# A change to a kernel

A Trainium2 kernel in raw Bass. Each change is traced through the code before it is run; then its result is given, and at the end why.

## The inputs

The reference program's inputs, by name, type and shape:

~~~text
x: float32 [3125, 64]
src: int32 [100000]
dst: int32 [100000]
edge_attr_128: float32 [100000, 128]
edge_attr_64: float32 [100000, 64]
edge_type_32: int32 [100000]
L0_gnn_relation_weight: float32 [32, 64, 64]
L0_gnn_res_w1: float32 [64, 64]
L0_gnn_res_w2: float32 [64, 64]
L2_gnn_W_f: float32 [256, 64]
L2_gnn_b_f: float32 [64]
L2_gnn_W_s: float32 [256, 64]
L2_gnn_b_s: float32 [64]
L3_gnn_W1l: float32 [64, 320]
L3_gnn_b1l: float32 [320]
L3_gnn_W1r: float32 [64, 320]
L3_gnn_b1r: float32 [320]
L3_gnn_att1: float32 [5, 64]
L3_gnn_bias1: float32 [64]
L3_gnn_W2l: float32 [64, 320]
L3_gnn_b2l: float32 [320]
L3_gnn_W2r: float32 [64, 320]
L3_gnn_b2r: float32 [320]
L3_gnn_att2: float32 [5, 64]
L3_gnn_bias2: float32 [64]
L3_gnn_Wfc: float32 [64, 64]
L3_gnn_bfc: float32 [64]
~~~

## The kernel

This version passes the check below. Parts that the changes do not touch are left out, as marked.

~~~python
from contextlib import ExitStack, contextmanager
import concourse.bass as bass
from concourse import mybir
P = 128
N, D = 3125, 64
E = 100000
R = 32
H = 5
HD = H * D
DE = 128
NB = N // 125
NR = P * NB
# ... lines 13 to 17 left out
K = 28
NCH = J // K
CE = 128
CS = 2 * CE
CH = EP // CS
# ... lines 23 to 27 left out
S = NT * TS
# ... lines 29 to 31 left out
EG = 4
CW = P * EG
NC = EP // CW
WN = NB
# ... lines 36 to 39 left out
U = 6
FP = 16
assert LS >= NC + NWIN + 1 and LS % (2 * U) == 0 and NC % 2 == 0
WR = 42
ZC = D + 2
ZH = H * ZC
TR = ZH + D
KC = 12
# ... lines 48 to 51 left out
CR, CQ = 112, J // 112
PN, BP = 4, 8
NP = 1568
# ... lines 55 to 63 left out
class Chain:
    def __init__(self, eng, sem):
        self.eng, self.sem, self.n, self.turn = eng, sem, 0, None
    def count(self):
        return self.n if self.turn is None else self.turn + self.n
    def mark(self, ins):
        self.n += 1
        ins.then_inc(self.sem, 1)
        return self.count()
    def wait(self, at=None):
        self.eng.wait_ge(self.sem, self.count() if at is None else at)
    def link(self, ins):
        self.mark(ins)
        self.wait()
    def begin(self, i, each):
        self.before, self.each, self.turn = self.n, each, i * each
    def end(self, turns):
        assert self.n - self.before == self.each, (self.n - self.before, self.each)
        self.n = self.before + self.each * turns
        self.turn = None
class Space:
# ... lines 85 to 89 left out
    def ps(self, name, shape, dt=f32):
        return self.ctx.enter_context(self.nc.psum_tensor(self.own(name), shape, dt))
    def sem(self, name):
        self.sems.append(self.ctx.enter_context(self.nc.semaphore(self.own(name))))
        return self.sems[-1]
# ... lines 95 to 112 left out
def setup(nc, g, a):
# ... lines 114 to 124 left out
    with phase(nc) as s:
# ... lines 126 to 137 left out
        rows = s.sem("rows")
        zeroed, zeros = s.sem("zeroed"), s.sem("zeros_stored")
        zerof = s.sb("zerof", [P, D])
        with nc.Block() as block:
# ... lines 142 to 166 left out
            def _(v):
# ... lines 168 to 186 left out
                v.wait_ge(rows, 1)
# ... lines 188 to 197 left out
            def _(pe):
# ... lines 199 to 201 left out
                pe.matmul(psR[:, 1, 0:P], ones[:, :], diag[:, 1, :], start=True, stop=True).then_inc(rows, 1)
def gather_columns(pool, table, width, index, stage, buf, c, i, k, done, staged):
    c.link(pool.tensor_copy(stage[:, k, :], index[:, bass.ds((i * 2 + k) * K, K)]))
    pool.sem_inc(staged, 1)
    for j in range(K):
        pool.indirect_dma_start(buf[:, k, j, 0:width] if width == buf.shape[3] else buf[:, k, j, D:2 * D], None,
                                table, bass.IndirectOffsetOnAxis(stage[:, k, j:j + 1], 0)).then_inc(done[k], 16)
def first_tables(nc, g, a):
    g.hpST, g.same = g.pairs.sb("hpST", [P, J], i32), g.pairs.sb("same", [P, NP])
# ... lines 211 to 213 left out
    PT = NP // CR
    with phase(nc) as t:
        w = t.sb("relw", [P, R * D])
        xT = t.sb("xT", [P, 2, P])
        stage = t.sb("stage", [P, 2, R, 2 * D])
# ... lines 219 to 226 left out
        last, last_i = t.sb("last", [CR, CQ]), t.sb("last_i", [CR, CQ], i32)
        upto, pair_i, pair = t.sb("upto", [CR, J]), t.sb("pair_i", [CR, PT + 1], i32), t.sb("pair", [CR, PT + 1])
        column, same = t.sb("column", [CR, PT + 1]), t.sb("same_p", [CR, PT])
# ... lines 230 to 236 left out
        first_i, first = t.sb("first_i", [CH // 7, 7], i32), t.sb("first", [CH // 7, 7])
        ones, iotaI = t.sb("ones", [P, P]), t.sb("iotaI", [P, P], i32)
        diag = t.sb("diag", [CH // 7, 7, CH // 7])
        win, begin = t.sb("win", [P, CH]), t.sb("begin", [P, CH])
# ... lines 241 to 243 left out
        before = t.sb("before", [P, max(SQ, PT) + 1, J], bf16)
# ... lines 245 to 254 left out
        with nc.Block() as block:
            @block.sync
            def _(sp):
# ... lines 258 to 273 left out
                sp.dma_start(g.pair_same.rearrange("(p t) -> p t", p=CR), same[:, :]).then_inc(place_out, 16)
                sp.dma_start(g.pair_group.rearrange("(p t) -> p t", p=CR), pgroup_i[:, :]).then_inc(place_out, 16)
                sp.wait_ge(place_out, 32)
                sp.dma_start(g.same[:, :], g.pair_same.partition_broadcast(P)).then_inc(place_in, 16)
# ... lines 278 to 285 left out
            def _(pool):
# ... lines 287 to 298 left out
                for q in range(SQ):
                    for n, name in enumerate(("src", "dst")):
                        pool.indirect_dma_start(raw[:, n, q, :], None, a[name].rearrange("(c e) -> c e", e=CS),
                                                bass.IndirectOffsetOnAxis(chG_i[:, q:q + 1], 0)).then_inc(got_rows, 16)
                pool.wait_ge(keys_out, 16)
                pool.wait_ge(chosen, 1)
                for t in range(PT):
                    pool.indirect_dma_start(keys[:, t, :], None, g.key_rows,
                                            bass.IndirectOffsetOnAxis(column_i[:, t:t + 1], 0)).then_inc(got_keys, 16)
# ... lines 308 to 312 left out
            def _(pe):
                for b in range(NB):
# ... lines 315 to 319 left out
                    for h in range(2):
                        if b >= 1:
                            pe.wait_ge(half_out[h], b)
                        for q in range(2):
                            end = pe.matmul(psH[:, h, q * 512:(q + 1) * 512], xT[:, b % 2, :],
                                            w[:, (2 * h + q) * 512:(2 * h + q + 1) * 512], start=True, stop=True)
                        end.then_inc(half_made[h], 1)
                    if b == 1:
                        pe.wait_ge(wide, 1)
                        for q in range(7):
                            at = (q % 4) * (CH // 7)
                            end = pe.matmul(psX[:, q // 4, at:at + CH // 7], ones[0:CH // 7, :], diag[:, q, :],
                                            start=True, stop=True)
                        end.then_inc(spread, 1)
                pe.wait_ge(hidden, 1)
                pe.wait_ge(cols, 1)
                for q in range(CQ):
                    end = pe.transpose(psX[:, q // 4, (q % 4) * CR:(q % 4 + 1) * CR], hps[:, q, :], g.ident[0:CR, 0:CR])
                end.then_inc(turned, 1)
# ... lines 339 to 349 left out
            def _(act):
# ... lines 351 to 362 left out
                for b in range(NB):
# ... lines 364 to 372 left out
                    act.dma_start(g.hpx[0:NR * R, :].rearrange("(p b r) c -> p b (r c)", b=NB, r=R)[:, b, :],
                                  stage[:, b % 2].rearrange("p r c -> p (r c)")).then_inc(hpx_out[b % 2], 16)
# ... lines 375 to 379 left out
            def _(v):
# ... lines 381 to 397 left out
                c.link(v.tensor_copy(last[:, :], dst_i[:, :, CE - 1]))
# ... lines 399 to 409 left out
                c.link(v.tensor_tensor(begin[:, :], begin[:, :], win[:, :], ALU.add))
                def chunks(out, bounds, at, rows, n):
                    c.link(v.tensor_tensor(before[0:rows, 0:n, 0:CH], bounds[0:rows, :].unsqueeze(1).to_broadcast([rows, n, CH]),
                                           at[:, :].unsqueeze(2).to_broadcast([rows, n, CH]), ALU.is_le))
                    c.link(v.tensor_reduce(out[:, :], before[0:rows, 0:n, 0:CH], X, ALU.add))
                    c.link(v.tensor_scalar(out[:, :], out[:, :], -1.0, None, ALU.add))
                chunks(chG, begin, stepG, SP, SQ)
# ... lines 417 to 425 left out
                c.mark(v.tensor_tensor(same[:, :], column[:, 1:PT + 1], column[:, 0:PT], ALU.is_equal))
# ... lines 427 to 429 left out
                chunks(chR, begin, stepR, SP, SQ + 1)
# ... lines 431 to 451 left out
                c.link(v.tensor_copy(g.pair_base[:, :], g.pair_rel[:, 0:NP:BP]))
                rel = g.pair_rel[:, :].rearrange("o (b i) -> o b i", i=BP)
                c.mark(v.tensor_tensor(rel, rel, g.pair_base[:, :].unsqueeze(2).to_broadcast([1, NP // BP, BP]), ALU.subtract))
                v.wait_ge(keys_in, 1)
                c.link(v.tensor_tensor(keys[:, :, :], keys[:, :, :], pgroup[:, :].unsqueeze(2).to_broadcast([CR, PT, CE]), ALU.subtract))
# ... lines 457 to 459 left out
                for q in range(CQ):
                    c.mark(v.tensor_copy(g.hpST[:, q:J:CQ], psX[:, q // 4, (q % 4) * CR:(q % 4 + 1) * CR]))
# ... lines 462 to 468 left out
class Tiles:
    GS = 4
    NG = (TS + GS - 1) // GS
    RING = 3
    FIRST = 3
    UNITS = (slice(0, FIRST * GS), slice(FIRST * GS, TS))
    WIDE = TS - FIRST * GS
    def __init__(self, nc, g, s, tiles):
        self.nc, self.g, self.tiles = nc, g, tiles
        self.cols = s.sb("cols", [P, 2, 2, self.WIDE, 2], bf16)
        self.hot = s.sb("hot", [P, 2, 2 * self.WIDE, P, 2], bf16)
        self.tile = s.sb("tile", [P, tiles, NB, TC], bf16)
        self.numbers, self.unit = s.sb("lane_numbers", [P, 2, P], bf16), s.sb("unit", [P, P], bf16)
        self.half = s.sb("half_lane", [P, 2])
# ... lines 483 to 493 stand in the diff
        v.tensor_tensor(self.hot[:, k], self.cols[:, k].rearrange("p w s e -> p (w s) e").unsqueeze(2).to_broadcast([P, 2 * self.WIDE, P, 2]),
                        self.iota[:, :, :].unsqueeze(1).to_broadcast([P, 2 * self.WIDE, P, 2]), ALU.is_equal
                        ).then_inc(self.hot_made[k], 1)
    def dve_begin(self, c, v, lane):
        half = self.half
# ... lines 499 to 503 left out
        v.tensor_copy(self.unit[:, :], self.g.ident[:, :]).then_inc(self.rows_made, 1)
        c.link(v.memset(self.cols[:, :, :, :, :], -1.0))
        v.wait_ge(self.spread, 2)
    def pe_begin(self, pe):
        pe.wait_ge(self.rows_made, 3)
# ... lines 509 to 516 stand in the diff
            pe.wait_ge(self.hot_made[k], tile + 1)
        pe.wait_ge(self.moved, tile * NG + n + 1)
        for j in range(min(GS, TS - n * GS)):
            st = n * GS + j - self.UNITS[k].start
            for e in range(2):
# ... lines 522 to 530 stand in the diff
        act.sem_inc(self.moved, self.RING)
        for k in range(self.tiles):
            act.sem_inc(self.stored[k], 16)
    def move(self, act, i, r, n):
# ... lines 535 to 541 stand in the diff
        tile = i * self.tiles + r
        sp.wait_ge(self.moved, tile * self.NG + (self.NG + self.RING))
        at = bass.ds(tile * P, P) if not isinstance(tile, int) else slice(tile * P, (tile + 1) * P)
        sp.dma_start(self.g.adj[at, :], self.tile[:, r].rearrange("p a c -> p (a c)")).then_inc(self.stored[r], 16)
    def sp_end(self, sp, turns):
        for r in range(self.tiles):
            sp.wait_ge(self.stored[r], (turns + 1) * 16)
def relation_rows(nc, g, a):
    M = NP // BP // NCH
    PC, W = M * BP, BP * CE
    LAST = NCH // 2 - 1
    TB = 3
    UNIT_AT = {0: (0, 1), 3: (1, 0), 5: (1, 1), 7: (2, 0), 10: (2, 1), 12: (3, 0)}
    parts_at = [[divmod(q, Tiles.NG) for q in range(TB * Tiles.NG * n // (2 * M), TB * Tiles.NG * (n + 1) // (2 * M))]
                for n in range(2 * M)]
    assert M * BP * NCH == NP and TB * (NCH // 2) == NT and TB * Tiles.NG % Tiles.RING == 0
    with phase(nc) as s:
        stage, rows = s.sb("stage_i", [P, 2, K], i32), s.sb("rows_s", [P, 2, K, 2 * D])
        locs, near = s.sb("pair_loc", [P, 2, PC * CE], u8), s.sb("near", [P, 2, W], bf16)
        hot, window = s.sb("pair_hot", [P, 2, W]), s.sb("window", [P, 2, BP, D])
        run, same = s.sb("pair_run", [P, 2, PC, D]), s.sb("same_c", [P, 2, PC])
        lane_i, lane = s.sb("lane_i", [P, 1], i32), s.sb("lane", [P, 1])
        psP = s.ps("psP", [P, 2, BP * D])
# ... lines 565 to 572 stand in the diff
        blocks = g.hpx[0:NR * R, :].rearrange("(n r) c -> r n c", r=PN * R)
        with nc.Block() as block:
            @block.sync
            def _(sp):
                for k in range(2):
                    sp.sem_inc(run_out[k], 16)
                def load_locs(x, k):
                    sp.dma_start(locs[:, k, :], g.pair_locs.rearrange("p e -> (p e)")[bass.ds(x * (PC * CE), PC * CE)].partition_broadcast(P)
                                 ).then_inc(locs_in[k], 16)
                def store_runs(x, k):
                    sp.wait_ge(chained, x * PC + (PC + 17))
                    sp.dma_start(g.dst_runs[:, bass.ds(x * PC, PC), :], run[:, k]).then_inc(run_out[k], 16)
                def turn(i, first, last):
                    for k in range(2):
                        x = i * 2 + k
                        base = nc.values_load_multi_w_load_instructions(
                            g.pair_base[0:1, bass.ds(x * M, M)], engines=[mybir.EngineType.SP], min_val=0, max_val=NR // PN - BP,
                            skip_runtime_bounds_check_because="bounded where the table is made")[1]
                        for m in range(M):
                            n = k * M + m
                            sp.wait_ge(paired, batch(i, n) + 1)
                            sp.dma_start(window[:, n % 2], blocks[:, bass.ds(base[m], BP), 0:D]).then_inc(window_in[n % 2], 16)
                            if m == 2:
                                if not (last and k == 1):
                                    sp.wait_ge(hot_ready, x * M + 1)
                                    load_locs(x + 1, 1 - k)
                            if n == 2 and not first:
                                tiles.store(sp, i - 1, 2)
                            if n == 7:
                                tiles.store(sp, i, 0)
                            if n == 12:
                                tiles.store(sp, i, 1)
                            if m == 4 and not (first and k == 0):
                                store_runs(x - 1, 1 - k)
                load_locs(0, 0)
                turn(0, True, False)
                with sp.Fori(1, LAST) as i:
                    turn(i, False, False)
                turn(LAST, False, True)
                store_runs(NCH - 1, 1)
                tiles.store(sp, LAST, 2)
                tiles.sp_end(sp, NCH // 2)
                for k in range(2):
# ... lines 616 to 630 stand in the diff
                pe.sem_inc(paired, 2)
                with pe.Fori(0, NCH // 2) as i:
                    for n in range(2 * M):
                        k, m = divmod(n, M)
                        rel = nc.values_load_multi_w_load_instructions(
                            g.pair_rel[0:1, bass.ds(batch(i, n) * BP, BP)], engines=[mybir.EngineType.PE], min_val=0, max_val=BP - 1,
# ... lines 637 to 644 stand in the diff
                        last.then_inc(paired, 1)
                        for r, part in parts_at[n]:
                            tiles.products(pe, i, r, part)
            @block.scalar
            def _(act):
                for k in range(2):
# ... lines 651 to 656 stand in the diff
                    if m == 0:
                        act.wait_ge(locs_in[k], i * 16 + 16)
                    act.wait_ge(paired, batch(i, n) + 1)
# ... lines 660 to 666 stand in the diff
                            pair_hots(i, n + 1)
                        elif not last:
# ... lines 669 to 685 stand in the diff
            @block.vector
            def _(v):
                c = Chain(v, dve_c)
                v.sem_inc(chained, 16)
                v.wait_ge(numbered, 1)
                v.tensor_copy(lane[:, :], lane_i[:, :]).then_inc(laned, 1)
                v.wait_ge(laned, 1)
                v.memset(run[:, 1, PC - 1, :], 0.0).then_inc(chained, 1)
                tiles.dve_begin(c, v, lane)
                tiles.one_hots(c, v, 0, 0)
                def runs(i, n):
                    k, m = divmod(n, M)
                    if m == 0:
                        v.tensor_copy(same[:, k, :], g.same[:, bass.ds((i * 2 + k) * PC, PC)]).then_inc(told, 1)
                        v.wait_ge(told, i * 2 + k + 1)
                        v.wait_ge(run_out[k], i * 16 + 16)
                    v.wait_ge(paired, batch(i, n) + 3)
                    for j in range(BP):
                        at = m * BP + j
                        v.wait_ge(chained, batch(i, n) * BP + (j + 17))
                        v.scalar_tensor_tensor(run[:, k, at, :], run[:, k, at - 1, :] if at else run[:, 1 - k, PC - 1, :],
                                               same[:, k, at:at + 1], psP[:, n % 2, j * D:(j + 1) * D], ALU.mult,
                                               ALU.add).then_inc(chained, 1)
                def turn(i, last):
                    for n in range(2 * M):
                        runs(i, n)
                        if n in UNIT_AT and not (last and UNIT_AT[n][0] == TB):
                            r, half = UNIT_AT[n]
                            tiles.one_hots(c, v, i * TB + r, half)
                before = c.n
                with v.Fori(0, LAST) as i:
                    c.begin(i, len(UNIT_AT))
# ... lines 718 to 721 left out
                c.end(LAST)
                turn(LAST, True)
def relation_scores(nc, g):
    B, HK = 4, K // 2
    TURNS = NCH // B
    with phase(nc) as s:
        dst_z, ef, t = (s.sb(n, [P, B, K, D]) for n in ("dst_z", "ef", "t_z"))
        sc, sj, rows = s.sb("sc", [P, B, K]), s.sb("sj", [P, J]), s.sb("score_r", [CR, CQ, CE])
        psS = s.ps("psS", [P, 2, 512])
# ... lines 731 to 736 left out
        psC, psE = s.ps("psC", [P, 512]), s.ps("psE", [P, 512])
        hot, counted = ([s.sem(f"{n}{k}") for k in range(2)] for n in ("hot", "counted"))
        made, dve, degrees, total, before, sq, sqd = (
            s.sem(n) for n in ("made", "dve", "degrees", "total", "before", "sq", "sqd"))
# ... lines 741 to 751 left out
        with nc.Block() as block:
            @block.sync
            def _(sp):
                with sp.Fori(0, TURNS) as i:
                    for k in range(B):
# ... lines 757 to 760 left out
                        sp.dma_start(t[:, k].rearrange("p j c -> p (j c)"), g.t_rows[:, bass.ds(x * (K * D), K * D)]).then_inc(t_in[k], 16)
                        load_dst(sp, mybir.EngineType.SP, x, k, 0)
                sp.wait_ge(moved, 1)
                sp.dma_start(g.score_rows[0].rearrange("(q r e) -> r q e", q=CQ, e=CE), rows[:, :, :]).then_inc(stored, 16)
# ... lines 765 to 778 left out
            def _(act):
                for k in range(B):
                    load_dst(act, mybir.EngineType.Activation, k, k, HK)
                def turn(i, last):
                    for k in range(B):
                        x = i * B + k
                        act.wait_ge(summed, x + (B + 1))
                        act.activation(ef[:, k], ef[:, k], ACT.Tanh).then_inc(tanh, 1)
                        if not last:
                            load_dst(act, mybir.EngineType.Activation, x + B, k, HK)
                with act.Fori(0, TURNS - 1) as i:
# ... lines 790 to 794 left out
            def _(v):
# ... lines 796 to 805 left out
                def count(i, k):
                    x, h = i * B + k, k % 2
                    v.wait_ge(counted[h], i * (B // 2) + (k // 2 + 1))
                    c.mark(v.tensor_copy(cols[:, h, 0, :], dstP[:, bass.ds(x * K, K)]))
                    c.link(v.tensor_copy(cols[:, h, 1, :], dstB[:, bass.ds(x * K, K)]))
                    v.tensor_tensor(hotP[:, h], cols[:, h, 0, :].unsqueeze(2).to_broadcast([P, K, P]),
                                    iotaB[:, :].unsqueeze(1).to_broadcast([P, K, P]), ALU.is_equal).then_inc(hot[h], 1)
                    v.tensor_tensor(hotB[:, h], cols[:, h, 1, :].unsqueeze(2).to_broadcast([P, K, NB]),
                                    iotaB[:, 0:NB].unsqueeze(1).to_broadcast([P, K, NB]), ALU.is_equal).then_inc(hot[h], 1)
# ... lines 815 to 827 left out
                def turn(i, last):
                    for k in range(B):
                        if k + 1 < B:
                            add(i, k + 1)
                        elif not last:
                            add(i + 1, 0)
                        count(i, k)
                        reduce(i, k)
# ... lines 836 to 845 left out
                for h in range(2):
                    v.wait_ge(turned, h + 1)
                    lo, hi = (0, 4) if h == 0 else (4, CQ)
                    end = v.tensor_copy(rows[:, lo:hi, :], psS[0:CR, h, 0:(hi - lo) * CE].rearrange("r (q e) -> r q e", e=CE))
                end.then_inc(moved, 1)
                deg, cum, tot, start, has = (w[:, n, :] for n in range(5))
                t1, q, cross, end, t2 = (w[:, n, :] for n in range(5, 10))
# ... lines 853 to 887 left out
            def _(pe):
                for h in range(2):
                    pe.sem_inc(counted[h], 1)
                pe.wait_ge(made, 4)
                pe.matmul(psC[:, 0:NB], zero[:, :], zero[:, 0:NB], start=True, stop=False, skip_group_check=True)
                with pe.Fori(0, NCH // 2) as i:
                    for h in range(2):
                        pe.wait_ge(hot[h], i * 2 + 2)
# ... lines 896 to 898 left out
                        last.then_inc(counted[h], 1)
                pe.matmul(psC[:, 0:NB], zero[:, :], zero[:, 0:NB], start=False, stop=True,
                          skip_group_check=True).then_inc(degrees, 1)
                pe.wait_ge(scored, NCH)
                for q in range(CQ):
                    end = pe.transpose(psS[0:CR, q // 4, (q % 4) * CE:(q % 4 + 1) * CE], sj[:, q * CR:(q + 1) * CR], g.ident[:, :])
                    if q in (3, CQ - 1):
                        end.then_inc(turned, 1)
# ... lines 907 to 909 left out
def carry_over(nc, g, s, heads, first, last, out, combine):
# ... lines 911 to 914 left out
    ps = s.ps("ps_carry", [P, 2, P])
    pt = s.ps("ps_carried", [P, 2, D])
    ready, turned, scanned, back, chain = (s.sem(f"carry_{n}") for n in ("ready", "turned", "scanned", "back", "chain"))
    with nc.Block() as block:
# ... lines 919 to 936 left out
        def _(pe):
            pe.transpose(ps[0:heads, 0, :], last, g.ident[:, :])
            pe.transpose(ps[0:heads, 1, :], first, g.ident[:, :]).then_inc(turned, 1)
# ... lines 940 to 943 left out
    for stage, combine in (("max", ALU.max), ("sum", ALU.add)):
# ... lines 945 to 1002 left out
def scan_columns(v, out, data, prev, cont, first, last):
    for f in range(first, last):
        end = v.tensor_tensor_scan(out[:, :, f], cont, data[:, :, f], prev[:, f:f + 1], ALU.mult, ALU.add)
# ... lines 1006 to 1035 left out
    def turn(self, act, i, k):
        act.wait_ge(self.scanned, i * 2 + k + 3)
        act.wait_ge(self.free[k], i + 1)
        act.activation(self.run[:, k], self.sums[:, k].rearrange("p c j -> p j c"), ACT.Copy).then_inc(self.ready, 1)
# ... lines 1040 to 1051 left out
def weighted_sums(nc, g):
    with phase(nc) as s:
        rows, ws = s.sb("rows", [P, 2, K, D]), s.sb("ws", [P, 2, K])
        sums = Sums(g, s, [s.pool_sem(g, k) for k in range(2)])
        flags = s.ps("flags_w", [P, 2, 512])
        got = [s.sem(f"got{k}") for k in range(2)]
        dve_c, weighted, relaid, firsts = s.sem("dve_c"), s.sem("weighted"), s.sem("relaid"), s.sem("firsts")
        zero, zeroed, zeros = s.sb("zero_rows", [P, (EP + NR) * D // P // 16]), s.sem("zeroed"), s.sem("zeros_stored")
        with nc.Block() as block:
            @block.sync
            def _(sp):
                with sp.Fori(0, NCH // 2) as i:
                    for k in range(2):
                        sp.wait_ge(relaid, i * 2 + k + 1)
                        sp.dma_start(rows[:, k].rearrange("p j c -> p (j c)"),
                                     g.x_src[0:EP, :].rearrange("(p j) c -> p (j c)", p=P)[:, bass.ds((i * 2 + k) * (K * D), K * D)]
                                     ).then_inc(got[k], 16)
            @block.vector
            def _(v):
                c = Chain(v, dve_c)
                sums.dve_begin(c, v)
                def weigh(i, k):
                    c.link(v.tensor_copy(ws[:, k, :], g.score[:, 0, bass.ds((i * 2 + k) * K, K)]))
                    v.wait_ge(got[k], i * 16 + 16)
# ... lines 1076 to 1091 left out
                def turn(i, last):
                    weigh(i, 1)
                    scan(i, 0)
                    if not last:
                        weigh(i + 1, 0)
                    scan(i, 1)
# ... lines 1098 to 1109 left out
            def _(act):
# ... lines 1111 to 1117 left out
                def relay(i, k):
# ... lines 1119 to 1123 left out
                    act.activation(sums.msg[:, k], rows[:, k].rearrange("p j c -> p c j"), ACT.Copy).then_inc(relaid, 1)
                def turn(i, last):
                    relay(i, 1)
                    sums.turn(act, i, 0)
                    if not last:
                        relay(i + 1, 0)
                    sums.turn(act, i, 1)
# ... lines 1131 to 1139 left out
class NodeSums:
# ... lines 1141 to 1147 left out
    def ends(self, pool, lo, hi):
        for b in range(lo, hi):
            pool.indirect_dma_start(self.out[:, b, :], None, self.g.scanned,
                                    bass.IndirectOffsetOnAxis(self.g.idxEnd[:, b:b + 1], 0)).then_inc(self.got_e, 16)
    def carries(self, pool):
        pool.wait_ge(self.kept, 16)
        for b in range(NB):
            pool.indirect_dma_start(self.part[:, b, :], None, self.g.carry,
                                    bass.IndirectOffsetOnAxis(self.g.idxCar[:, b:b + 1], 0)).then_inc(self.got_c, 16)
# ... lines 1157 to 1213 left out
        S, nout = len(srcs), out.shape[3]
# ... lines 1215 to 1247 left out
def layernorm(v, c, data, tmp, stat, var_ready, std_ready, at=1):
# ... lines 1249 to 1258 left out
def root(act, stat, var_ready, std_ready, at=1):
    act.wait_ge(var_ready, at)
    act.activation(stat[:, 2, :], stat[:, 1, :], ACT.Sqrt).then_inc(std_ready, 1)
def relation_output(nc, g, a, nbh):
    with phase(nc) as s:
# ... lines 1264 to 1267 left out
        ps = s.ps("psw", [D, 2, D])
# ... lines 1269 to 1308 left out
        self.later, self.last = t.sb("later", [TC, TC]), t.sb("last", [TC, TC])
# ... lines 1310 to 1319 left out
        later, last, mine, equal, cross = self.later, self.last, self.mine, self.equal, self.cross
# ... lines 1321 to 1344 left out
def propagate(nc, g, y, joins, scale, final):
    B = 3
    with phase(nc) as s:
# ... lines 1348 to 1353 left out
        join_in, joined, kept, scaled, low, high, split, got, chain = (
            s.sem("join_in"), s.sem("joined"), s.sem("kept"), s.sem("scaled"), s.sem("low"), s.sem("high"), s.sem("split"), s.pool_sem(g, 0), s.sem("chain"))
        halves = (slice(0, 13), slice(13, NB))
        with nc.Block() as block:
# ... lines 1358 to 1397 left out
            def _(v):
# ... lines 1399 to 1417 left out
                if final:
                    v.wait_ge(got, WD * 16)
                    c.link(v.tensor_tensor(y[:, :, :], y[:, :, :], g.dinv[:, :].unsqueeze(2).to_broadcast([P, NB, D]), ALU.mult))
            @block.scalar
            def _(act):
                for k in range(B):
                    act.sem_inc(stored[k], 16)
                for n, told in ((0, high), (1, low)):
                    for h, at in enumerate(halves):
                        act.wait_ge(scaled, 2 * n + h + 1)
                        act.activation(parts[:, at, n, :], rest[:, at], ACT.Copy).then_inc(told, 1)
# ... lines 1429 to 1446 left out
def add_norm(nc, g, terms, first=None):
# ... lines 1448 to 1462 left out
def put_nodes(nc, g, h):
    with phase(nc) as s:
        put, sent, got = s.sem("put"), s.pool_sem(g, 0), s.pool_sem(g, 1)
# ... lines 1466 to 1501 left out
def gated_convolution(nc, g, a):
    G = 4
    NG = K // G
    SPR = 4
    with phase(nc) as s:
# ... lines 1507 to 1519 left out
        stage = s.sb("stage_i", [P, 2, K], i32)
        both = s.sb("both", [P, 2, K, 2 * D])
# ... lines 1522 to 1525 left out
        gate, core = s.sb("gate", [P, 4, G, D]), s.ps("core", [P, 2, G, D])
# ... lines 1527 to 1529 left out
        two = lambda name: [s.sem(f"{name}{k}") for k in range(2)]
        loaded_s, loaded_e, spread = (two(n) for n in ("starts_in", "ea_in", "spread"))
        got = [s.pool_sem(g, k) for k in range(2)]
        dve_c, pool_c, staged, w_in = s.sem("dve_c"), s.sem("pool_c"), s.sem("staged"), s.sem("w_in")
        turned, both_out, made, logs, low, sig, chained, multiplied = (
# ... lines 1535 to 1537 left out
        with nc.Block() as block:
# ... lines 1539 to 1555 left out
                def turn(i, last):
                    load_edges(i, 0)
                    load_starts(i, 1)
                    load_edges(i, 1)
                    if not last:
                        load_starts(i + 1, 0)
                    sums.store(sp, i, 0)
                    sp.wait_ge(sums.stored[0], i * 16 + 16)
                    sp.sem_inc(sums.free[0], 1)
# ... lines 1565 to 1616 left out
                def turn(i, first):
                    for n in range(2 * NG + 2):
                        if n == 4 and not first:
                            sums.turn(act, i - 1, 1)
                            sums.store(act, i - 1, 1)
                        if n == NG + 5:
                            sums.turn(act, i, 0)
                            act.wait_ge(sums.stored[1], i * 16 + 16)
                            act.sem_inc(sums.free[1], 1)
                        if n < 2 * NG:
                            act.wait_ge(turned, grp(i, 0, n) + ahead)
                            act.wait_ge(made, grp(i, 0, n) + (ahead - 2))
                            act.activation(bothT[:, n % 2], psB[:, n % 2], ACT.Copy).then_inc(both_out, 1)
                        if 1 <= n <= 2 * NG:
                            q = n - 1
                            act.wait_ge(made, grp(i, 0, q) + ahead)
                            if q >= 4:
                                act.wait_ge(low, grp(i, 0, q - 4) + 1)
                            act.activation(la[:, q % 4], psZ[:, q % 4], ACT.Abs).then_inc(chained, 1)
                            act.wait_ge(chained, i * (4 * NG) + 2 * q + 1)
                            act.activation(la[:, q % 4], la[:, q % 4], ACT.Exp, scale=-1.0).then_inc(chained, 1)
                            act.wait_ge(chained, i * (4 * NG) + 2 * q + 2)
                            act.activation(la[:, q % 4], la[:, q % 4], ACT.Ln, bias=1.0).then_inc(logs, 1)
                        if n >= 2:
                            q = n - 2
                            act.wait_ge(low, grp(i, 0, q) + 1)
                            act.activation(gate[:, q % 4], gate[:, q % 4], ACT.Exp).then_inc(sig, 1)
# ... lines 1644 to 1650 left out
            def _(v):
# ... lines 1652 to 1657 left out
                def spread_starts(i, k, part, parts):
# ... lines 1659 to 1662 left out
                    end = scan_columns(v, both[:, k], starts[:, k], both[:, 1 - k, K - 1, 0:D], cont_row,
# ... lines 1664 to 1678 left out
                def turn(i, last):
                    for n in range(2 * NG + 3):
                        if 0 <= n - 1 < SPR:
                            spread_starts(i, 1, n - 1, SPR)
                        if 0 <= n - NG - 1 < SPR and not last:
                            spread_starts(i + 1, 0, n - NG - 1, SPR)
                        if n >= 3:
                            multiply(i, n - 3)
                        if 1 <= n <= 2 * NG:
                            q = n - 1
                            v.wait_ge(logs, grp(i, 0, q) + 1)
                            if q >= 2:
                                v.wait_ge(multiplied, grp(i, 0, q - 2))
                            v.scalar_tensor_tensor(gate[:, q % 4], psZ[:, q % 4, :, 0:D], 0.0, la[:, q % 4, :, 0:D],
                                                   ALU.min, ALU.subtract)
                            v.scalar_tensor_tensor(core[:, q % 2], psZ[:, q % 4, :, D:2 * D], 0.0, la[:, q % 4, :, D:2 * D],
                                                   ALU.max, ALU.add).then_inc(low, 1)
# ... lines 1696 to 1741 left out
def window_steps(g, a, t, psW, psT):
    first_i, first = t.sb("wfirst_i", [NC // 2, 2], i32), t.sb("wfirst", [NC // 2, 2])
    ones, iotaI = t.sb("wones", [P, P]), t.sb("wiotaI", [P, WN], i32)
    diag, begin = t.sb("wdiag", [NC // 2, 2, NC // 2]), t.sb("wbegin", [P, NC])
    chunk_i, step_i = t.sb("wchunk_i", [P, 2, NC // 2], i32), t.sb("wstep_i", [LP, LQ], i32)
    before = t.sb("wbefore", [LP, LQ, NC], bf16)
# ... lines 1748 to 1750 left out
        t.sem(n) for n in ("loaded", "made", "dve", "spread", "wide", "chosen", "rows_in", "ready", "turned", "kept", "back"))
    got = t.pool_sem(g, 2)
# ... lines 1753 to 1824 left out
def edge_tables(g, a, t, psP, psT):
# ... lines 1826 to 1841 left out
    upto_out, upto_in, parted, counted, chosen, rows_in, ready, turned, tab, back = (
        t.sem(n) for n in ("upto_out", "upto_in", "parted", "counted", "chosen", "rows_in", "ready", "turned", "tab", "back"))
    got = t.pool_sem(g, 3)
# ... lines 1845 to 1955 left out
def gat_edges(nc, g, h, selfs):
    G = 2
    NG = KC // G
    SLOTS = 4
    KS = 2 * KC // SLOTS
    GS = KS // G
    with phase(nc) as s:
        stage = s.sb("stage_i", [P, SLOTS, KS], i32)
        rows, near = s.sb("rows_p", [P, SLOTS, KS, TR]), s.sb("near", [3 * WR, KC * CE], bf16)
        parts = s.sb("parts_r", [3 * WR, NWR, ZH], bf16)
        locs, hot = s.sb("locs", [3 * WR, 2, KC * CE], bf16), s.sb("hot_t", [3 * WR, 2, KC * CE], bf16)
# ... lines 1967 to 1970 left out
        two = lambda name: [s.sem(f"{name}{k}") for k in range(2)]
        locs_in, sent, tab_put = (two(n) for n in ("locs_in", "sent", "tab_put"))
        slots = lambda name: [s.sem(f"{name}{k}") for k in range(SLOTS)]
        used, stored, index_in = (slots(n) for n in ("slot_used", "stored", "index_in"))
        got = [s.pool_sem(g, k) for k in range(SLOTS)]
        dve_c, staged, put, parts_in, cleared = (
            s.sem(n) for n in ("dve_c", "staged", "x_put", "parts_in", "cleared"))
        hot_made, made, added, prod, scored, neared = (s.sem(n) for n in ("hot_made", "made", "added", "prod", "scored", "neared"))
# ... lines 1979 to 1987 left out
        with nc.Block() as block:
            @block.sync
            def _(sp):
# ... lines 1991 to 2007 left out
                def load_index(i, k):
                    at = bass.ds(i * (SLOTS * KS) + k * KS, KS)
                    sp.dma_start(stage[:, k, :], g.srcT[:, at]).then_inc(index_in[k], 16)
# ... lines 2011 to 2116 left out
                def turn(i, last):
                    for n in range(2 * NG + 2):
                        if n < 2 * NG:
                            k, m = divmod(n, NG)
                            v.wait_ge(made, grp(i, n) + 2 * NG)
                            slot, at = divmod(n, GS)
                            if at == 0:
                                v.wait_ge(got[slot], i * (16 * KS) + 16 * KS)
                            here = psZ[:, n % 4, :, 0:ZH]
                            v.tensor_tensor(here, here, rows[:, slot, at * G:(at + 1) * G, 0:ZH], ALU.add).then_inc(added, 1)
                        if 1 <= n <= 2 * NG:
                            q = n - 1
                            v.wait_ge(added, grp(i, q))
                            if q % GS == GS - 1:
                                v.sem_inc(used[q // GS], 1)
                            v.wait_ge(scored, grp(i, q))
                            v.scalar_tensor_tensor(lz[:, q % 2], psZ[:, q % 4, :, 0:ZH], 0.0,
                                                   att.unsqueeze(1).to_broadcast([P, G, ZH]), ALU.max, ALU.mult).then_inc(prod, 1)
                        if n >= 2:
                            q = n - 2
                            k, m = divmod(q, NG)
                            v.wait_ge(prod, grp(i, q) + 4)
                            v.tensor_reduce(sc[:, k, m * G:(m + 1) * G, :], lz[:, q % 2].rearrange("p g (h c) -> p g h c", c=ZC),
                                            X, ALU.add).then_inc(scored, 1)
                            if m == NG - 1:
                                v.wait_ge(scored, grp(i, q) + 2)
                                c.link(v.tensor_copy(g.sj[:, :, bass.ds((i * 2 + k) * KC, KC)], sc[:, k].rearrange("p j h -> p h j")))
# ... lines 2144 to 2209 left out
def gat_peaks(nc, g):
    with phase(nc) as s:
# ... lines 2212 to 2215 left out
        chain, found, shifted, copied, exped, kept = (
# ... lines 2217 to 2231 left out
        with nc.Block() as block:
# ... lines 2233 to 2251 left out
            def _(sp):
                rows = lambda t: t.rearrange("(p j) h -> p (j h)", p=P)
# ... lines 2254 to 2258 left out
def gat_sums(nc, g, acc, peak):
    PIECE, AHEAD, OWN = 28, 2, 4
    with phase(nc) as s:
# ... lines 2262 to 2264 left out
        hot = s.ps("hotw", [P, 2, U * EG, WN])
        ps = s.ps("ps_steps", [P, 2, 2, 512])
        two = lambda name: [s.sem(f"{name}{k}") for k in range(2)]
        got_x, stepped = two("x_in"), two("stepped")
        ready, marked, weighed, copied, added, laid = (
# ... lines 2270 to 2308 left out
                def turn(i, first):
                    at = pick(mybir.EngineType.Activation, 0, i * (2 * U))
                    for k in range(2):
                        lay(i * 2 + k, k, at)
                        if first:
                            act.wait_ge(stepped[k], 1)
                        else:
                            copy(i - 1, k)
                        for j in range(OWN, U):
                            load_x(act, k, j, at[k * U + j])
# ... lines 2319 to 2332 left out
                def turn(i):
                    at = pick(mybir.EngineType.Pool, 1, i * (2 * U))
                    for k in range(2):
                        pool.wait_ge(copied, i * 2 + k + 3)
                        for j in range(U):
                            here = acc[:, bass.ds(at[k * U + j], WC)]
                            pool.wait_ge(added, i * (2 * U) + k * U + (j + 2 * U))
                            pool.tensor_tensor(here, here, part[:, k, j * WC:(j + 1) * WC], ALU.add).then_inc(added, 1)
# ... lines 2341 to 2380 left out
                def turn(i, last):
                    for k in range(2):
                        weigh(i, k)
                        if not (last and k == 1):
                            v.wait_ge(weighed, i * 2 + k + 2)
                            mark(i * 2 + k + 1, 1 - k)
# ... lines 2387 to 2391 left out
def gat_output(nc, g, acc, peak, selfs, out):
    with phase(nc) as s:
# ... lines 2394 to 2397 left out
        ps = s.ps("ps_out", [P, 4, 512])
# ... lines 2399 to 2475 left out
def build(nc, a, out):
# ... lines 2477 to 2480 left out
    g.hpx = scratch("hpx", (NR * R, 2 * D))
    g.x_src = scratch("x_src", (JX * P, D))
# ... lines 2483 to 2500 left out
    g.dst_runs, g.t_rows, g.ef_rows = scratch("dst_runs", (P, NP, D)), scratch("t_rows", (P, J * D)), a["ef"]
    with g.ctx:
# ... lines 2503 to 2515 left out
        with phase(nc) as s:
# ... lines 2517 to 2521 left out
            with phase(nc) as t:
                copied = t.sem("copied")
# ... lines 2524 to 2595 left out
~~~

## The check

Each version is built for the chip and then run in the instruction-level simulator with its race detector on. The run must end, and the outputs must be finite and agree with the reference within bounds. A version can fail by a data race, a semaphore race, a deadlock, NaN or inf, wrong values, a read of memory that it has not written, or a refusal by the build. The simulator fills memory that was never written with NaN and refuses most reads of bytes that still belong to an earlier tile.

## Change 1, to the kernel above

~~~diff
--- before.py
+++ after.py
@@ -483,11 +483,11 @@
         self.iota = s.ps("iota_w", [P, P, 2], bf16)
         self.ps = s.ps("psA", [P, self.RING, 512])
         self.rows_made, self.spread = s.sem("rows_made"), s.sem("iota_spread")
-        self.hot_made, self.hot_used = ([s.sem(f"{n}{k}") for k in range(2)] for n in ("hot_made", "hot_used"))
+        self.hot_made = [s.sem(f"hot_made{k}") for k in range(2)]
         self.stored = [s.sem(f"tile_stored{k}") for k in range(tiles)]
         self.counted, self.moved = s.sem("counted"), s.sem("moved")
     def one_hots(self, c, v, tile, k):
-        v.wait_ge(self.hot_used[k], tile + 1)
+        v.wait_ge(self.counted, tile * self.NG + (self.NG if k else self.FIRST))
         n, lo = self.UNITS[k].stop - self.UNITS[k].start, self.UNITS[k].start
         at = bass.ds(tile * TS + lo, n) if not isinstance(tile, int) else slice(tile * TS + lo, tile * TS + lo + n)
         c.link(v.tensor_copy(self.cols[:, k, :, 0:n, :], self.g.colsT[:, :, :, at].rearrange("p w e s -> p w s e")))
@@ -509,8 +509,7 @@
         for e in range(2):
             pe.transpose(self.iota[:, e * (P // 2):(e + 1) * (P // 2), :].rearrange("p w e -> p (w e)"), self.numbers[:, e, :],
                          self.unit[:, :]).then_inc(self.spread, 1)
-        for k in range(2):
-            pe.sem_inc(self.hot_used[k], 1)
+        pe.sem_inc(self.counted, self.NG)
     def products(self, pe, i, r, n):
         NG, GS, k, tile = self.NG, self.GS, int(n >= self.FIRST), i * self.tiles + r
         if n in (0, self.FIRST):
@@ -522,9 +521,6 @@
                 last = pe.matmul(self.bank(r, n)[:, j * TC:(j + 1) * TC], self.hot[:, k, st, :, e],
                                  self.hot[:, k, self.WIDE + st, 0:TC, e], start=e == 0, stop=e == 1)
         last.then_inc(self.counted, 1)
-        if n in (self.FIRST - 1, NG - 1):
-            pe.wait_ge(self.counted, tile * NG + n + 1)
-            pe.sem_inc(self.hot_used[k], 1)
     def bank(self, r, n):
         return self.ps[:, (r * self.NG + n) % self.RING]
     def act_begin(self, act):
@@ -535,7 +531,7 @@
         tile, m = i * self.tiles + r, min(self.GS, TS - n * self.GS)
         if n == 0:
             act.wait_ge(self.stored[r], i * 16 + 16)
-        act.wait_ge(self.counted, tile * self.NG + n + 1)
+        act.wait_ge(self.counted, tile * self.NG + (self.NG + n + 1))
         act.activation(self.tile[:, r, :, n * self.GS * WD:(n * self.GS + m) * WD],
                        self.bank(r, n)[:, 0:m * TC].rearrange("p (s a) -> p a s", a=NB), ACT.Copy).then_inc(self.moved, 1)
     def store(self, sp, i, r):
@@ -565,8 +561,9 @@
         got = [s.pool_sem(g, k) for k in range(2)]
         two = lambda name: [s.sem(f"{name}{k}") for k in range(2)]
         locs_in, window_in, run_out, t_out, x_out = (two(n) for n in ("locs_in", "window_in", "run_out", "t_out", "x_out"))
-        dve_c, copied, staged, numbered, laned, told = (
-            s.sem(n) for n in ("dve_c", "copied", "staged", "numbered", "laned", "told"))
+        index_in = two("index_in")
+        dve_c, staged, numbered, laned, told = (
+            s.sem(n) for n in ("dve_c", "staged", "numbered", "laned", "told"))
         paired, neared, hot_ready, chained = (s.sem(n) for n in ("paired", "neared", "hot_ready", "chained"))
         tiles = Tiles(nc, g, s, TB)
         batch = lambda i, n: i * (2 * M) + n
@@ -616,15 +613,16 @@
                     sp.wait_ge(run_out[k], (NCH // 2 + 1) * 16)
             @block.gpsimd
             def _(pool):
-                c = Chain(pool, copied)
                 pool.iota(lane_i[:, :], pattern=[[1, 1]], base=-1, channel_multiplier=-1).then_inc(numbered, 1)
                 with pool.Fori(0, NCH // 2) as i:
-                    c.begin(i, 2)
                     for k in range(2):
+                        pool.wait_ge(index_in[k], i * 16 + 16)
                         pool.wait_ge(t_out[k], i * 16 + 16)
                         pool.wait_ge(x_out[k], i * 16 + 16)
-                        gather_columns(pool, g.hpx, 2 * D, g.hpST, stage, rows, c, i, k, got, staged)
-                c.end(NCH // 2)
+                        pool.sem_inc(staged, 1)
+                        for j in range(K):
+                            pool.indirect_dma_start(rows[:, k, j, :], None, g.hpx,
+                                                    bass.IndirectOffsetOnAxis(stage[:, k, j:j + 1], 0)).then_inc(got[k], 16)
             @block.tensor
             def _(pe):
                 tiles.pe_begin(pe)
@@ -637,8 +635,9 @@
                             skip_runtime_bounds_check_because="bounded where the table is made")[1]
                         pe.wait_ge(window_in[n % 2], i * (16 * M) + (n // 2 + 1) * 16)
                         pe.wait_ge(hot_ready, batch(i, n) + 1)
-                        pe.wait_ge(chained, batch(i, n) * BP + 9)
                         for j in range(BP):
+                            if j in (0, BP // 2):
+                                pe.wait_ge(chained, batch(i, n) * BP + (5 + j))
                             last = pe.matmul(psP[:, n % 2, j * D:(j + 1) * D], hot[:, n % 2, j * CE:(j + 1) * CE],
                                              window[:, n % 2, bass.ds(rel[j], 1), :].rearrange("p o c -> p (o c)"),
                                              start=True, stop=True)
@@ -651,6 +650,8 @@
                     act.sem_inc(t_out[k], 16)
                     act.sem_inc(x_out[k], 16)
                 tiles.act_begin(act)
+                for k in range(2):
+                    act.dma_start(stage[:, k, :], g.hpST[:, k * K:(k + 1) * K]).then_inc(index_in[k], 16)
                 act.wait_ge(laned, 1)
                 def pair_hots(i, n):
                     k, m = divmod(n, M)
@@ -660,7 +661,18 @@
                     act.activation(near[:, n % 2, :], locs[:, k, m * W:(m + 1) * W], ACT.Abs, bias=lane[:, 0:1]).then_inc(neared, 1)
                     act.wait_ge(neared, batch(i, n) + 1)
                     act.activation(hot[:, n % 2, :], near[:, n % 2, :], ACT.Relu, bias=1.0, scale=-1.0).then_inc(hot_ready, 1)
-                def turn(i, last):
+                def load_index(i, k):
+                    act.dma_start(stage[:, k, :], g.hpST[:, bass.ds((i * 2 + k) * K, K)]).then_inc(index_in[k], 16)
+                def store_rows(i, k, last):
+                    x = i * 2 + k
+                    act.wait_ge(got[k], i * (16 * K) + 16 * K)
+                    act.dma_start(g.t_rows.rearrange("p (j c) -> p j c", c=D)[:, bass.ds(x * K, K), :],
+                                  rows[:, k, :, 0:D]).then_inc(t_out[k], 16)
+                    act.dma_start(g.x_src.rearrange("(j p) c -> p j c", p=P)[:, bass.ds(x * K, K), :],
+                                  rows[:, k, :, D:2 * D]).then_inc(x_out[k], 16)
+                    if not last:
+                        load_index(i + 1, k)
+                def turn(i, first, last):
                     for n in range(2 * M):
                         k, m = divmod(n, M)
                         if n + 1 < 2 * M:
@@ -669,17 +681,16 @@
                             pair_hots(i + 1, 0)
                         for r, part in parts_at[n]:
                             tiles.move(act, i, r, part)
-                        if m == M - 1:
-                            x = i * 2 + k
-                            act.wait_ge(got[k], i * (16 * K) + 16 * K)
-                            act.dma_start(g.t_rows.rearrange("p (j c) -> p j c", c=D)[:, bass.ds(x * K, K), :],
-                                          rows[:, k, :, 0:D]).then_inc(t_out[k], 16)
-                            act.dma_start(g.x_src.rearrange("(j p) c -> p j c", p=P)[:, bass.ds(x * K, K), :],
-                                          rows[:, k, :, D:2 * D]).then_inc(x_out[k], 16)
+                        if m == 0 and k == 0 and not first:
+                            store_rows(i - 1, 1, False)
+                        if m == 0 and k == 1:
+                            store_rows(i, 0, last)
                 pair_hots(0, 0)
-                with act.Fori(0, LAST) as i:
-                    turn(i, False)
-                turn(LAST, True)
+                turn(0, True, False)
+                with act.Fori(1, LAST) as i:
+                    turn(i, False, False)
+                turn(LAST, False, True)
+                store_rows(LAST, 1, True)
                 for k in range(2):
                     act.wait_ge(t_out[k], (NCH // 2 + 1) * 16)
                     act.wait_ge(x_out[k], (NCH // 2 + 1) * 16)
~~~

### Trace

1. Hunks in order.
- H1: `hot_used` is removed; `one_hots` waits on `counted`.
- H2: `pe_begin` pre-increments `counted` by NG.
- H3: `products` loses the `hot_used` signal.
- H4: the wait in `move` is shifted by NG.
- H5: new semaphores `index_in[0..1]`; `copied` is removed.
- H6: Pool no longer copies into `stage`; it waits on `index_in`, increments `staged`, and gathers into `rows`.
- H7: the PE wait on `chained` goes from `batch*8+9` to `+5` at j=0 and `+9` at j=4; it guards `psP`.
- H8: two ScalarE DMAs `hpST` to `stage`.
- H9, H10: `load_index`, `store_rows`, a peeled first turn, the stores moved to `m == 0`.

2. Constants. BP=8, NP=1568, NP//BP=196. `UNIT_AT` has keys up to 12 and the sync code uses n==12, so 2M ≥ 13. M divides 196: M=7 gives NCH=28, J=784, CQ=7, which agrees with the 7 transposes. LAST=13 and there are 14 turns. The value of NG is in lines left out; it stays symbolic.

3. `counted` against `one_hots`. After T tiles and p parts, counted = NG + T·NG + p.
- k=1, tile t waits for `t*NG + NG`: all parts of tiles 0..t-1 are done. The old `hot_used[1] >= t+1` meant the same. Tile 0 is met by the pre-increment.
- k=0, tile t waits for `t*NG + 3` = NG + (t-1)·NG + 3: parts 0..2 of tile t-1 are done, the last readers of `hot[:, 0]`. This matches the old meaning.
- Tile 0, k=0 waits for 3. The old wait was 1, met by one pre-increment. The new one is met by the single step 0 to NG if NG ≥ 3; `UNITS[1]` is non-empty, so NG ≥ 4. The value 3 is jumped over, but only that one increment can meet it: every matmul increment needs `hot_made`, which follows this wait.
The increments sit on matmuls, and the Trainium skill, "TensorE: Matmul & The Clock Gate", states that matmuls start and end in program order. The reuse of `hot` remains guarded.

4. `move` waits for `tile*NG + NG + n + 1`, the old value plus the pre-increment. Tile 0, n=0 needs NG+1, the first product. The last tile, 41, n=NG-1 needs 43·NG, which is NG + 42·NG, the final count. Reachable and exact.

5. `stage` and `rows`, slot k.
- Pool turn i waits `index_in[k] >= 16i+16`. Turn 0 is fed by H8; turn i+1 by `load_index(i+1, k)` in `store_rows(i, k)`.
- `store_rows(i,0,last)` runs for i=0..13 and loads for i<13. `store_rows(i-1,1,False)` runs in turns 1..13 and loads index 1..13. `store_rows(13,1,True)` loads nothing. Each slot gets 14 loads; the highest column is 27·28+28=784=J.
- The overwrite of `stage[:, k]` follows `act.wait_ge(got[k], i*448+448)`, all 28 gathers that read it. One load per slot is in flight at a time.
- Pool overwrites `rows[:, k]` after `t_out[k]`, `x_out[k] >= 16i+16`, which is the pre-increment plus i stores. The final waits for 15·16 match 14 stores plus the pre-increment.
- A cycle? Gather (i,0) needs `store_rows(i-1,0)` from turn i-1; gather (i,1) needs `store_rows(i-1,1)` at turn i, n=0. ScalarE waits for (i,0) at n=7 of turn i and for (i,1) at n=0 of turn i+1. Pool waits only on DMAs that ScalarE has already issued by then. No cycle.
- `hpST` is written in `first_tables` by `v.tensor_copy(g.hpST[:, q:J:CQ], ...)`, an earlier phase. Both sides are i32 in SBUF, so there is no cast, and a plain copy from the ACT queue is legal.
This part holds.

6. `psP` layout. `psP = s.ps("psP", [P, 2, BP * D])`: each slot is 512 fp32, 2048 bytes, one whole bank. Batch b writes slot b%2, since 2M=14 is even. VectorE reads the slot in `runs` through `psP[:, n % 2, j * D:(j + 1) * D]`, eight reads per batch, over all 128 partitions.

7. Counting `chained`. `v.sem_inc(chained, 16)` and the memset give 17. Read j of batch b raises it to 17 + 8b + j + 1. The DVE wait `8b + j + 17` confirms this numbering. All reads of batch b-2 are done at 17 + 8(b-1) = 8b+9, exactly the old PE wait.

8. The new PE wait. At j=0 PE waits for 8b+5 = 17 + 8(b-2) + 4: only reads j=0..3 of batch b-2 are done. At j=4 it waits for 8b+9.
- b=0: waits 5 and 9, met at 16. b=1: waits 13 (met at 16) and 17. Neither slot has earlier readers.
- b=2: j=0 waits 21, four reads of batch 0. Matmuls j=0..3 then write columns 0..255 of slot 0 while DVE may still read columns 256..511 of slot 0 (reads that raise `chained` to 22..25).
- b=100: waits 805 and 809, the same pattern. b=195: waits 1565 and 1569.
By address the accesses are ordered: columns 0..255 were read before, and columns 256..511 are written only after 8b+9. By bank they are not. The Trainium skill, "PSUM — Partial Sum Buffer", states that a TensorE write and a VectorE read in one bank and quadrant collide even at disjoint columns, and that guards must go by bank and quadrant, not by address.

9. Does another wait close the gap at b=2? The PE waits before j=0 are taken in turn.
- `hot_ready >= 3`: `pair_hots` for batch 2 waits on `paired >= 3` (matmuls of batch 0) and on `locs_in`. It is issued after the moves and stores of n=0. A move waits on `counted`, which depends on `hot_made[0]` for tile 0, issued by DVE before `runs(0,0)`. Nothing there follows a DVE read of `psP`.
- `window_in[0] >= 32`: sync waits `paired >= 3`; its waits on `chained` come at m==4 and are skipped in the first turn for k=0.
- The products at `parts_at[0]` and `parts_at[1]`: they begin with tile 0, part 0. If one of them reaches part 3, it waits on `hot_made[1]`, issued after `runs(0,0)`, which would order batch 2 after the reads of batch 0. That depends on NG: 3·NG·2//14 ≥ 4 needs NG ≥ 10.
- Even then, such a cover exists only at the six `UNIT_AT` points of a turn. `one_hots` is issued after runs n = 0, 3, 5, 7, 10, 12. For batch 3, the reads of batch 1 follow the `one_hots` at n=0 and precede the one at n=3, which follows `runs(0,3)` and hence the matmuls of batch 3. No `hot_made` can cover batch 3, whose j=0 waits only for 29 while batch 1's reads end at 33.
So at batch 3 at the latest, matmul writes into slot 1's bank are unordered with DVE reads j=4..7 of batch 1.

10. Remaining places. `start=True` on each matmul clears written-bits in the bank but leaves data, so values are not lost that way. The relaxed waits cannot deadlock. Removing the sequencer wait in `products` removes no order on `psP`. `staged` has no printed waiter in this phase. The peeled turn adds instructions but no buffers.

11. Weighing. The `counted`, `index_in` and store changes close at every trip checked. The one open fault is H7: TensorE writes half of a `psP` bank while VectorE may still read the other half, with no semaphore between them. The missing order holds on every schedule and recurs through the loop, from batch 2 or 3 of the first turn. The forecast is failure by a PSUM bank conflict, reported as a data race; a pass would require the detector to judge these accesses by address only.

Verdict before the run: it fails with a data race (chance of passing: 17 in 100).

### Result

The version failed with a data race.

~~~text
PsumBankConflict: PSUM bank conflict (core 0): PE WRITE(psP) and the earlier DVE READ(psP) both use PSUM bank 0, partitions 0-31, and nothing orders them: the earlier instruction is DVE instruction #110 and engine PE is only synchronized with DVE instructions through #106.
Prior Instruction I-4033 : DVE TensorScalarPtr wait:S[chained]>=R[DVE_tmp_4030] out=[dt.float32@pair_run_set+448:[[7168, 128], [1, 64]]] in=[dt.float32@pair_run_set+384:[[7168, 128], [1, 64]], dt.float32@same_c_set+7:[[112, 128], [1, 1]], dt.float32@psP_set+448:[[1024, 128], [1, 64]]] op0=AluOpType.mult reverse0=False op1=AluOpType.add reverse1=False apply_transpose=False is_tensor_scalar_addr=False is_scalar_tensor_tensor=True is_tensor_tensor_scan=False negate_second_output=False  update:S[chained]++1
Current Instruction I-2114 :  PE Matmult out=[dt.float32@psP_set:[[1024, 128], [1, 64]]] in=[dt.float32@window_set:R[PE_tmp_2112][[1024, 128], [1, 64]], dt.float32@pair_hot_set:[[2048, 128], [1, 128]]] start_tensor_calc=True stop_tensor_calc=True tile_size=(128, 128) tile_position=(0, 0) 
~~~

## Trying a fix

Steps 8 and 9 found this fault. DVE #110 reads `psP` at +448, j=7; PE is synchronized through #106, j=3, because `(5 + j)` at j=0 counts only four reads. A repair that keeps this layout of `psP` must order all eight before the first matmul writes that bank.

~~~diff
--- before.py
+++ after.py
@@ -636,7 +636,6 @@
                         pe.wait_ge(window_in[n % 2], i * (16 * M) + (n // 2 + 1) * 16)
                         pe.wait_ge(hot_ready, batch(i, n) + 1)
+                        pe.wait_ge(chained, batch(i, n) * BP + 9)
                         for j in range(BP):
-                            if j in (0, BP // 2):
-                                pe.wait_ge(chained, batch(i, n) * BP + (5 + j))
                             last = pe.matmul(psP[:, n % 2, j * D:(j + 1) * D], hot[:, n % 2, j * CE:(j + 1) * CE],
                                              window[:, n % 2, bass.ds(rel[j], 1), :].rearrange("p o c -> p (o c)"),
~~~

Before batch b writes its slot, `chained` must reach 8b+9, which is 17 + 8(b-1): all eight reads of batch b-2 are done, so the whole bank is free. The wait needs nothing from batch b itself and stood in the passing kernel, so it adds no cycle. No buffer grows. The remaining risk is a fault in the `counted`, `index_in` or store changes that this one hid; their counts close on recounting, so a pass is likely. Chance of passing: 93 in 100.

The patched version passed the check.

The run confirms that the wait for `8b + 9` ahead of the loop orders the whole bank; the patched version was not run on a chip. This cures the fault, since all eight results of a batch share that bank. It gives up H7, the early start of matmuls j=0..3, and keeps the other hunks. Those passed only together, so no run tested the `counted`, `index_in` or store changes alone.

## Why change 1 failed

The rule that decides goes by bank and quadrant: the Trainium skill, "PSUM — Partial Sum Buffer", states that a TensorE write and a VectorE read collide there even at disjoint columns. Before the change, `pe.wait_ge(chained, batch(i, n) * BP + 9)` stood ahead of the loop over j and protected the whole slot.

By that page a chip would raise `PSUM_COLLISION` and could read wrong data whenever the two overlap in time (not run).

The trace in hindsight. Step 8 decided it, and its numbers recount correctly.

Step 9 says `pair_hots` for batch 2 waits "on `locs_in`". That wait stands under `if m == 0`, and batch 2 has m=2, so it is not issued; the conclusion stands. The same step places that call after the "stores of n=0", but `store_rows(i - 1, 1, False)` stands under `not first`, so the first turn has no store at n=0.

Step 2 picked M=7 without a printed J, and its "7 transposes" are no independent check: the printed `range(7)` loop issues matmuls, and the transposes run over `range(CQ)`. The value is right all the same: the stride 7168 = 2·56·64 in the message confirms PC=56, M=7.

Steps 3 and 9 kept NG symbolic, but the printed lines bound it. In `move`, the rearrange with `a=NB` makes TC equal to NB·WD, and the slice that ends at `(n * self.GS + m) * WD` must fit in TC, so TS is at most NB = 25 and NG at most 7. Part 3 of tile 0 therefore comes after the matmuls of batch 2, and no `hot_made[1]` covers that batch. This agrees with the reported pair, a read at n=0 against a write to slot 0.

To carry over. When a wait that guards reuse of a PSUM buffer is split so that a matmul starts after only part of the earlier reads, compute which bank and quadrant each part lies in. The wait must cover every outstanding read in the bank and quadrants being written, not only the reads of the same columns.
